# A change to a kernel

A Trainium2 kernel in raw Bass. Each change is traced through the code before it is run; then its result is given, and at the end why.

## The inputs

From the reference program:

~~~python
kernel_name = 'mk_gnn_ffn_d1_gnn_r8_d37eb0'
~~~

The reference program's inputs, by name, type and shape:

~~~text
x: float32 [6250, 256]
src: int32 [100000]
dst: int32 [100000]
L0_gnn_W1: float32 [512, 256]
L0_gnn_g1: float32 [512]
L0_gnn_b1: float32 [512]
L0_gnn_W2: float32 [256, 512]
L0_gnn_g2: float32 [256]
L0_gnn_b2: float32 [256]
L0_ffn_W1: float32 [256, 1024]
L0_ffn_b1: float32 [1024]
L0_ffn_Wg: float32 [1024, 8]
L0_ffn_bg: float32 [8]
L0_ffn_Wd: float32 [8, 1024, 256]
L0_ffn_bd: float32 [8, 256]
~~~

## The kernel

This version passes the check below. Parts that the changes do not touch are left out, as marked.

~~~python
from contextlib import ExitStack
import concourse.bass as bass
from concourse import mybir
F32, F16, I32, F32R = mybir.dt.float32, mybir.dt.float16, mybir.dt.int32, mybir.dt.float32r
I16, U8 = mybir.dt.int16, mybir.dt.uint8
ACT = mybir.ActivationFunctionType
ALU = mybir.AluOpType
AX = mybir.AxisListType
P = 128
N, C, IC, HID, NEXP, NE = 6250, 256, 512, 1024, 8, 100000
EPS = 1e-5
NT = -(-N // P)
NP_ = NT * P
LAST = N - (NT - 1) * P
KC, KI, KH = C // P, IC // P, HID // P
WIN = 5
# ... lines 17 to 25 left out
HALF = 64
WJ = -(-HALF // WIN)
# ... lines 28 to 31 left out
TPG = 17
# ... lines 33 to 59 left out
def gnn_ffn_kernel(nc, x, src, dst, w1t, g1, b1, w2t, g2, b2, fw1, fb1, fwg, fbg, fwd, fbd, out, upto=99):
    with ExitStack() as ctx:
# ... lines 62 to 75 left out
        base = 16512
# ... lines 77 to 80 left out
        m.at = at
# ... lines 82 to 96 left out
        m.rows = at("rows", m.rows_at, [P, NT, RW], F32)
        m.w1 = at("fw1_parts", m.ff_at, [P, W1ITEMS, 2, 512], F16)
        m.end = END
        take = Place(m, R5)
        def small(name, shape, dt):
            return take(name, [P, *shape], dt)
# ... lines 103 to 105 left out
        m.id32 = small("id32", [P], F32)
        m.id16 = small("id16", [P], F16)
        m.iota_r = small("iota_r", [P], F16)
        m.iota_k = small("iota_k", [KEYS + 1], F16)
        m.ones = small("ones", [P], F32)
# ... lines 111 to 131 left out
        m.gsum, m.bsum, m.hsum = small("gsum", [KH], F32), small("bsum", [KH], F32), small("hsum", [1], F32)
        spare = Place(m, R3 + 37632 + GR * BT * 4 * C)
        m.asum, m.pw_asum, m.pw_rb = spare("asum", [P, NABS], F32), spare("pw_asum", [P, KH], F32), spare("pw_rb", [P, KH], F32)
        m.pw_prod, m.pw_inv = spare("pw_prod", [P, KH], F32), spare("pw_inv", [P, KH], F32)
# ... lines 136 to 143 stand in the diff
        m.ps = ctx.enter_context(nc.psum_tensor("ps", [P, 8, 512], F32))
        m.src_pad = nc.dram_tensor("src_pad", [EPAD], I32, kind="Internal").ap()
        m.dst_pad = nc.dram_tensor("dst_pad", [EPAD], I32, kind="Internal").ap()
        m.packed = nc.dram_tensor("packed", [EPAD], I32, kind="Internal").ap()
        m.edge_rows = nc.dram_tensor("edge_rows", [NROWS, P], I32, kind="Internal").ap()
        m.xn_dram = nc.dram_tensor("xn_dram", [NP_, 2 * C], F16, kind="Internal").ap()
        m.w1_dram = nc.dram_tensor("w1_dram", [W1ITEMS, P, 2 * 512], F16, kind="Internal").ap()
        m.wd_dram = nc.dram_tensor("wd_dram", [WDITEMS, P, 2 * 512], F16, kind="Internal").ap()
# ... lines 152 to 159 left out
        args.fw1, args.fb1, args.fwg, args.fbg, args.fwd, args.fbd = fw1, fb1, fwg, fbg, fwd, fbd
# ... lines 161 to 196 left out
        last = dve.scalar_tensor_tensor(y, t, 1.5, y, ALU.add, ALU.mult)
# ... lines 198 to 202 left out
def prepare(nc, m, a):
    HP = EROWS
    NH = EW // P
    NR = -(-NG * TPG // P)
# ... lines 207 to 212 left out
    at = lambda name, off, shape, dt: m.at(name, off, shape, dt)
# ... lines 214 to 218 left out
    take = Place(m, m.r3 + 37632)
# ... lines 220 to 224 left out
    take = Place(m, m.work)
# ... lines 226 to 234 left out
    row0, wn, over = take("row0", [WP, WJ], F32), take("win_n", [WP, WJ], F32), take("over", [WP, 2], F32)
# ... lines 236 to 241 left out
    shift, scale = take("t1_shift", [P, NT], F32), take("t1_scale", [P, NT], F32)
    assert take.next <= m.work + 8192
    S = m.short_sem
    s_pad, s_dst, s_src, s_low, s_words, s_packed, s_rows, s_kept = (S("a_" + n) for n in ("pad", "dst", "src", "low", "words", "packed", "rows", "kept"))
    s_const, s_oh, s_hist, s_histS, s_cnt, s_nrow = (S("a_" + n) for n in ("const", "oh", "hist", "histS", "cnt", "nrow"))
# ... lines 247 to 260 left out
    def sync(sp):
# ... lines 262 to 273 left out
        sp.dma_start(m.edge_rows, bass.AP(m.packed.tensor, 0, [[ROW, NROWS], [1, P]])).then_inc(s_rows, 16)
        sp.dma_start(m.dst_pad.rearrange("(p n) -> p n", n=EW), dst_i[:, :]).then_inc(s_kept, 16)
        sp.dma_start(m.src_pad.rearrange("(p n) -> p n", n=EW), src_i[:, :]).then_inc(s_kept, 16)
        scales[0](nc, sp)
        with nc.allow_non_contiguous_dma("batch norm's parameters to partitions"):
            for to, par in ((m.bn_g1, a.g1), (m.bn_b1, a.b1), (m.bn_g2, a.g2), (m.bn_b2, a.b2)):
                sp.dma_start(to[:, :], par.rearrange("(f p) -> p f", p=P)).then_inc(s_par, 16)
# ... lines 281 to 318 left out
    def gpsimd(pool):
# ... lines 320 to 323 left out
        pool.affine_select(out=tri[:, :], in_=tri[:, :], compare_op=ALU.is_ge, fill=0.0,
                           base=-1, pattern=[[1, P]], channel_multiplier=-1).then_inc(s_const, 1)
# ... lines 326 to 331 left out
        for s in range(2):
            pool.affine_select(out=sel[:, :], in_=sel[:, :], compare_op=ALU.not_equal, fill=1.0,
                               base=-HALF * s, pattern=[[-WIN, WJ]], channel_multiplier=1).then_inc(s_const, 1)
# ... lines 335 to 347 left out
        for mat in (m.id32, m.id16):
            pool.affine_select(out=mat[:, :], in_=mat[:, :], compare_op=ALU.not_equal, fill=1.0,
                               base=0, pattern=[[-1, P]], channel_multiplier=1).then_inc(s_const, 1)
# ... lines 351 to 358 left out
        pool.affine_select(out=step[:, :], in_=step[:, :], compare_op=ALU.not_equal, fill=-1.0,
                           base=0, pattern=[[-1, P]], channel_multiplier=1).then_inc(s_const, 1)
        pool.memset(lastrow[:, P - 1:P], 1.0).then_inc(s_const, 1)
        pool.affine_select(out=pick[:, :], in_=pick[:, :], compare_op=ALU.is_ge, fill=0.0,
                           base=0, pattern=[[1, NR * P]], channel_multiplier=-TPG).then_inc(s_const, 1)
# ... lines 364 to 367 left out
        pool.affine_select(out=step[:, :], in_=step[:, :], compare_op=ALU.not_equal, fill=1.0,
                           base=-1, pattern=[[-1, P]], channel_multiplier=1).then_inc(s_const, 1)
        pool.affine_select(out=pick[:, :], in_=pick[:, :], compare_op=ALU.is_ge, fill=0.0,
                           base=TPG - 1, pattern=[[-1, NR * P]], channel_multiplier=TPG).then_inc(s_const, 1)
# ... lines 372 to 427 left out
    def vector(dve):
        link = chain_on(m, dve)
# ... lines 430 to 456 left out
        def count(q):
# ... lines 458 to 481 left out
        for s in range(2):
            half = slice(HALF * s, HALF * (s + 1))
# ... lines 484 to 521 left out
        spread = m.ps[:, 7, 8:8 + 2 * NR].rearrange("p (c k) -> p c k", k=2)
# ... lines 523 to 564 left out
    order, at, extra = [], [], list(range(NBUILT, NG))
# ... lines 566 to 580 left out
def window(w):
    half, j = divmod(w, WJ)
    return half, j, min(WIN, HALF - WIN * j)
def aggregate_tensors(m):
    a = Names()
    take = Place(m, m.work)
# ... lines 587 to 589 left out
    take = Place(m, x_at)
    a.idl = take("x_idl", [P, P], F16)
    a.src, a.dst = take("x_src", [P, XT], I32), take("x_dst", [P, XT], I32)
    a.loc, a.base = take("x_loc", [P, XT], F32), take("x_base", [P, 1], F32)
    a.dis, a.item = take("x_dis", [P, 1], F32), take("x_item", [P, 1], F32)
    a.blk, a.prev, a.own = take("x_blk", [P, 1], F32), take("x_prev", [P, 1], F32), take("x_own", [P, 1], F32)
    a.at, a.at_i, a.blk_i = take("x_at", [P, 1], F32), take("x_at_i", [1, 1], I32), take("x_blk_i", [1, 1], I32)
# ... lines 597 to 604 left out
    a.powers = ffn_powers(m)
    S = m.sem
    a.s_oh, a.s_build, a.s_adj = S("agg_oh"), S("agg_build"), S("agg_adj")
    a.s_dense, a.s_dhi, a.s_dev, a.s_dtp, a.s_dout = S("agg_dense"), S("agg_dhi"), S("agg_dev"), S("agg_dtp"), S("agg_dout")
    a.s_gat = [S(f"agg_gat{q}") for q in range(GR)]
    a.s_kept, a.s_back = [S(f"agg_kept{q}") for q in range(3)], [S(f"agg_back{q}") for q in range(3)]
# ... lines 611 to 617 left out
def convert(m, a, args):
# ... lines 619 to 629 left out
    def load(sp, n):
        what, i = kind(n)
        if n >= RAWR:
            if n - RAWR < NABS:
                sp.wait_ge(a.s_abs, n - RAWR + 1)
            else:
                sp.wait_ge(a.s_cvlo, n - RAWR - NABS + 1)
        if what == "abs":
            k, q = divmod(i, NEXP // 2)
            from_, to = args.fwd[2 * q:2 * q + 2, k * P:(k + 1) * P, :].rearrange("e p c -> p e c"), raw(n).rearrange("p (e c) -> p e c", c=C)
        elif what == "x":
            if i < XITEMS - 1:
                from_, to = args.x[2 * i * P:2 * (i + 1) * P, :].rearrange("(t p) c -> p t c", p=P), raw(n).rearrange("p (t c) -> p t c", c=C)
            else:
                sp.wait_ge(a.s_zero, 2)
                from_, to = args.x[(NT - 1) * P:N, :], raw(n)[:LAST, 0:C]
        elif what == "w1":
            k, half = divmod(i, 2)
            from_, to = args.fw1[k * P:(k + 1) * P, half * 512:(half + 1) * 512], raw(n)
        else:
            e, k = divmod(i, KH // 2)
            from_, to = args.fwd[e, 2 * k * P:2 * (k + 1) * P, :].rearrange("(t p) c -> p t c", p=P), raw(n).rearrange("p (t c) -> p t c", c=C)
        sp.dma_start(to, from_).then_inc(a.s_raw[n % RAWR], 16)
# ... lines 653 to 727 left out
        half, j, _ = window(2 * g + i)
        w = 2 * (k - NBUILT) + half
        dve.tensor_scalar(a.oh_r[:, n % OHR, i, :], m.iota_r[:, :], m.keyrem[:, 1, j, w:w + 1], None, ALU.is_equal)
        last = dve.tensor_scalar(a.oh_k[:, n % OHR, i, :], m.iota_k[:, :], m.keyrem[:, 0, j, w:w + 1], None, ALU.is_equal)
# ... lines 732 to 737 left out
    at = 0
    for i in range(2):
        keys = window(2 * g + i)[2] * NT
        last = pe.matmul(m.ps[:, n % 3, at:at + keys], a.oh_r[:, n % OHR, i, :], a.oh_k[:, n % OHR, i, 0:keys],
                         start=True, stop=True)
# ... lines 743 to 750 left out
    half, j, first = window(2 * g)
# ... lines 752 to 759 left out
def aggregate(nc, m, args, second, table, agg, dis, lead=None):
# ... lines 761 to 779 left out
    def again(eng, before, each, after=None):
# ... lines 781 to 849 left out
            def link(ins):
                ins.then_inc(a.x_init, 1)
                before.n += 1
                dve.wait_ge(a.x_init, before.n)
# ... lines 854 to 876 left out
            def link(ins, n):
                ins.then_inc(a.x_chain, 1)
                dve.wait_ge(a.x_chain, it * CHAIN + n)
# ... lines 880 to 1106 left out
    def link(ins):
        m.chained += 1
        ins.then_inc(m.s_chain, 1)
        dve.wait_ge(m.s_chain, m.chained)
    return link
def linear(nc, m, a):
    take = Place(m, m.work)
# ... lines 1114 to 1118 left out
    one = take("n1_one", [1, 4], F32)
    raw, raw2 = m.w1_raw, m.at("w2_raw", m.r5, [P, KI, C], F32)
    take = Place(m, m.r4)
# ... lines 1122 to 1125 left out
    S = m.middle_sem
# ... lines 1127 to 1155 left out
    with nc.Block(no_gpsimd_drain=True) as block:
# ... lines 1157 to 1253 left out
        def _(act):
# ... lines 1255 to 1284 left out
            def table_high(i, bank):
                act.wait_ge(s_mm2, i + (1 + 2))
                act.activation(m.table2[:, bass.ds(i, 1), :C].rearrange("p a c -> p (a c)"), m.ps[:, bank, 0:C], ACT.Copy,
                               scale=m.dis2[:, bass.ds(i, 1)]).then_inc(s_thi, 1)
# ... lines 1289 to 1336 left out
def finish_gnn(nc, m, a):
# ... lines 1338 to 1341 left out
    take = Place(m, m.work)
# ... lines 1343 to 1347 left out
    S = m.sem
# ... lines 1349 to 1357 left out
    def sync(sp):
        def load(q):
            t0, k = groups[q]
            at = t0 % RT
            if t0 + k < NT:
                sp.dma_start(xr[:, at:at + k, :], a.x[t0 * P:(t0 + k) * P, :].rearrange("(t p) c -> p t c", p=P)).then_inc(s_in[q % RG], 16)
            else:
                sp.dma_start(xr[:LAST, at, :], a.x[t0 * P:N, :]).then_inc(s_in[q % RG], 16)
            sp.dma_start(xnr[:, at:at + k, :], m.xn_dram[t0 * P:(t0 + k) * P, :].rearrange("(t p) c -> p t c", p=P)).then_inc(s_in[q % RG], 16)
# ... lines 1367 to 1388 left out
        link = chain_on(m, dve)
# ... lines 1390 to 1445 left out
    def scalar(act, beside):
# ... lines 1447 to 1452 left out
        def normalise(q):
            t0, k = groups[q]
            act.wait_ge(s_shift3, q + 1)
            for i in range(t0, t0 + k):
                act.activation(m.rows[:, i, 0:C], m.rows[:, i, 0:C], ACT.Identity, bias=shift3[:, i:i + 1], scale=rs3[:, i:i + 1]).then_inc(m.s_normed, 1)
# ... lines 1458 to 1491 left out
def ffn_bounds(m, a):
    raw = m.at("w1f_abs", m.r1 + 20480, [P, KC, HID], F32)
    take = Place(m, m.r1 + 28672)
    wg_abs, babs = take("wg_abs", [P, KH, NEXP], F32), take("babs", [P, KH], F32)
    S = m.short_sem
# ... lines 1497 to 1509 left out
        link = chain_on(m, dve)
# ... lines 1511 to 1516 left out
    def sums(dve):
# ... lines 1518 to 1521 left out
def ffn_powers(m):
    s_low, s_lowT, s_one, s_G = (m.sem("h_" + n) for n in ("low", "lowT", "one", "G"))
    m.s_powers = m.sem("h_powers")
    asum, rb, prod, low, one, inv = m.pw_asum, m.pw_rb, m.pw_prod, m.pw_low, m.pw_one, m.pw_inv
    def turn(pe):
        pe.wait_ge(s_low, 1)
        pe.transpose(m.ps[:1, 0, 0:P], low[:, :], m.id32[:, :])
        pe.transpose(m.ps[:1, 0, P:2 * P], m.hsum[:, :], m.id32[:, :]).then_inc(s_lowT, 1)
    def spread(pe):
        pe.wait_ge(s_one, 2)
        pe.matmul(m.ps[:, 1, 0:2], m.ones[0:1, :], one[0:1, 0:2], start=True, stop=True).then_inc(s_G, 1)
    def on_vector(dve, stage):
        link = chain_on(m, dve)
        def power(out, bound):
            link(dve.tensor_scalar(out, bound, 1e-6, 1.0 / 32768.0, ALU.max, ALU.mult))
            link(dve.reciprocal(out, out))
            link(dve.tensor_scalar(out.bitcast(I32), out.bitcast(I32), 0x7F800000, None, ALU.bitwise_and))
        def inverse(out, x):
            link(dve.tensor_scalar(out.bitcast(I32), x.bitcast(I32), -1.0, float(254 << 23), ALU.mult, ALU.add))
        if stage == 0:
# ... lines 1542 to 1547 left out
            dve.tensor_reduce(low[:, :], prod[:, :], AX.X, ALU.min).then_inc(s_low, 1)
        elif stage == 1:
            dve.wait_ge(s_lowT, 1)
            dve.tensor_reduce(one[:, 0:1], m.ps[:1, 0, 0:P], AX.X, ALU.min).then_inc(s_one, 1)
            dve.tensor_reduce(one[:, 1:2], m.ps[:1, 0, P:2 * P], AX.X, ALU.max).then_inc(s_one, 1)
        else:
# ... lines 1554 to 1561 left out
            dve.sem_inc(m.s_powers, 1)
    return turn, spread, on_vector
def ffn(nc, m, a, lead):
    m.wd = m.at("wd", m.wd_at, [P, NEXP, KH // 2, 2, 2, C], F16)
    gate(nc, m, a, lead)
# ... lines 1567 to 1573 stand in the diff
assert MAXT * P >= N + NEXP * (P - 1) - P + 1 and REG >= NP_ + P
RW = C + 4
NQ = -(-NT // QT)
NPAIR = -(-NT // 2)
CHUNKS = NQ * KH
def gate_weights(m):
    g = Names()
    take = Place(m, m.work + 6144)
# ... lines 1582 to 1586 left out
def gate(nc, m, a, lead):
    rows = m.rows
    wg, bg = m.gw.wg, m.gw.bg
    take = Place(m, m.gw.next)
# ... lines 1591 to 1606 stand in the diff
    take = Place(m, m.ff_at + 8192)
    xt_hi, xt_lo = take("q_xt_hi", [P, 2, KC, QT * P], F16), take("q_xt_lo", [P, 2, KC, QT * P], F16)
    hf = take("q_hf", [P, HFR, QT * P], F32)
# ... lines 1610 to 1622 stand in the diff
    tiles = lambda i: min(QT, NT - QT * i)
    pair_tiles = lambda p: min(2, NT - 2 * p)
    highs_by_act = lambda c: sum(n % KH not in POOL_HIGH for n in range(c))
    turns_by_act = lambda c: sum(n % KH in ACT_TURNED for n in range(c))
    logit_bank = lambda i: LB[i % 2]
    rank_cols = lambda j: slice(RANKS + j * NEXP, RANKS + (j + 1) * NEXP)
    def blank(eng, at):
# ... lines 1630 to 1638 stand in the diff
    def pair_bank(p):
        bank = 7 if p == 1 else XB
        return m.ps[:, bank, :].rearrange("p (k n) -> p k n", k=KC)[:, :, 0:pair_tiles(p) * P]
    def wait_turned(eng, c):
        if c:
            eng.wait_ge(s_aturn, turns_by_act(c))
            eng.wait_ge(s_dturn, c - turns_by_act(c))
    def room_turned(eng, i):
        if i >= 2:
            eng.wait_ge(s_hscat, 16 * QT * (i - 1))
# ... lines 1649 to 1651 left out
        return (turned[:, i % 2, 0:n, :, h, :],
                m.ps[:, TURN + c % 2, 0:n * P].rearrange("p (j b w) -> p j b w", b=4, w=32))
    x_sync, x_gpsimd, x_tensor, x_scalar, x_vector = experts(nc, m, a)
    with nc.Block(no_gpsimd_drain=True) as block:
# ... lines 1656 to 1673 stand in the diff
            x_sync(sp)
        @block.gpsimd
        def _(pool):
            pool.iota(rows[:, :, C].bitcast(I32), [[P, NT]], base=0, channel_multiplier=1).then_inc(s_const, 1)
# ... lines 1678 to 1684 stand in the diff
            pool.affine_select(out=valid[:, :], in_=valid[:, :], compare_op=ALU.is_ge, fill=0.0,
                               base=LAST - 1, pattern=[[0, 1]], channel_multiplier=-1).then_inc(s_const, 1)
            pool.iota(prow[:, C:C + 1].bitcast(I32), [[0, 1]], base=N, channel_multiplier=0).then_inc(s_const, 1)
# ... lines 1688 to 1694 stand in the diff
            for half in range(2):
                pool.wait_ge(s_sel, half + 1)
                pool.affine_select(out=own[:, :], in_=own[:, :], compare_op=ALU.not_equal, fill=1.0,
                                   base=-32 * half, pattern=[[-1, NEXP]], channel_multiplier=1).then_inc(s_sel, 1)
            def high(c):
                i, h = divmod(c, KH)
                wide = tiles(i) * P
                pool.wait_ge(s_gelu, c + 1)
# ... lines 1703 to 1714 stand in the diff
                    t = QT * i + j
                    n = P if t < NT - 1 else LAST
                    pool.indirect_dma_start(m.sorted_h if what is turned else m.sorted_rows,
                                            bass.IndirectOffsetOnAxis(ap=slot[:n, t:t + 1], axis=0),
# ... lines 1719 to 1735 stand in the diff
        @block.tensor
        def _(pe):
            def transpose(p):
                pe.wait_ge(m.s_normed, min(2 * p + 2, NT))
                if p >= 2:
                    pe.wait_ge(s_xt, p)
                bank = 7 if p == 1 else XB
                for j in range(pair_tiles(p)):
                    for k in range(KC):
                        last = pe.transpose(m.ps[:, bank, k * 2 * P + j * P:k * 2 * P + (j + 1) * P],
                                            rows[:, 2 * p + j, k * P:(k + 1) * P], m.id32[:, :])
                last.then_inc(s_tr, 1)
            def hidden(c):
                i, h = divmod(c, KH)
                wide = tiles(i) * P
                if h == 0:
                    pe.wait_ge(s_xt, min(2 * i + 2, NPAIR))
                if c >= UB:
                    pe.wait_ge(s_gelu, c - UB + 1)
                half, at = divmod(h * P, 512)
# ... lines 1756 to 1760 left out
            def turn_and_logits(c):
# ... lines 1762 to 1765 left out
                if h == 0 and i >= 2:
                    pe.wait_ge(s_lgfree, i - 1)
                    pe.wait_ge(s_slot, i - 1)
# ... lines 1769 to 1775 left out
            def ranks(i):
                n, par = tiles(i), i % 2
                pe.wait_ge(s_oh, i + 1)
                if i >= 1:
                    pe.wait_ge(s_slot, i)
                for j in range(n):
                    pe.matmul(m.ps[:, logit_bank(i), rank_cols(j)], tri[:, :], oh[:, par, j, :], start=True, stop=j == 0)
                    for b in range(j):
                        pe.matmul(m.ps[:, logit_bank(i), rank_cols(j)], ones16[:, :], oh[:, par, b, :], start=False, stop=b == j - 1)
                for j in range(n):
                    last = pe.matmul(m.ps[:, logit_bank(i), rank_cols(QT)], ones16[:, :], oh[:, par, j, :],
                                     start=j == 0, stop=j == n - 1)
                last.then_inc(s_rk, 1)
            lead.tensor(pe, {16: lambda: transpose(0), 18: lambda: transpose(1)})
            pe.wait_ge(s_const, 8)
            for c in range(CHUNKS + 6):
# ... lines 1792 to 1803 stand in the diff
            def xt_high(p):
                act.wait_ge(s_tr, p + 1)
                if p >= 4:
                    act.wait_ge(s_up, KH * (p // 2 - 1))
                act.activation(xt_hi[pair_cols(p)], pair_bank(p), ACT.Copy).then_inc(s_xthi, 1)
            def gelu(c):
# ... lines 1810 to 1814 left out
                act.activation(hf[:, c % HFR, 0:wide], m.ps[:, c % UB, 0:wide], ACT.Gelu, bias=m.b1f[:, h:h + 1],
                               scale=m.unscale[:, 0:1]).then_inc(s_gelu, 1)
            def high(c):
# ... lines 1818 to 1824 left out
                act.activation(h_hi[:, c % HRING, 0:wide], hf[:, c % HFR, 0:wide], ACT.Copy, scale=m.beta[:, h:h + 1]).then_inc(s_ahigh, 1)
            def keep_turned(c):
                if c % KH not in ACT_TURNED:
                    return
                room_turned(act, c // KH)
# ... lines 1830 to 1851 stand in the diff
            link = chain_on(m, dve)
            link(dve.memset(ones16[:, :], 1.0))
            def xt_low(p):
                dve.wait_ge(s_xthi, p + 1)
                dve.tensor_tensor(xt_lo[pair_cols(p)], pair_bank(p), xt_hi[pair_cols(p)], ALU.subtract).then_inc(s_xt, 1)
            def low(c):
# ... lines 1858 to 1865 left out
                dve.scalar_tensor_tensor(h_lo[:, c % HRING, 0:wide], hf[:, c % HFR, 0:wide], m.beta[:, h:h + 1], h_hi[:, c % HRING, 0:wide],
                                         ALU.mult, ALU.subtract).then_inc(s_low, 1)
            def keep_turned(c):
# ... lines 1869 to 1872 left out
                to, from_ = turned_views(c)
                dve.tensor_copy(to, from_).then_inc(s_dturn, 1)
            def choose(i):
                n, par = tiles(i), i % 2
                t = slice(0, n)
                def lk(ins, k):
                    ins.then_inc(s_choose, 1)
                    dve.wait_ge(s_choose, i * 7 + k)
                dve.wait_ge(s_mix, KH * (i + 1))
                if i >= 1:
                    dve.wait_ge(s_pow, i)
# ... lines 1884 to 1889 left out
                dve.sem_inc(s_lgfree, 1)
                dve.sem_inc(s_now, 1)
# ... lines 1892 to 1896 left out
                dve.tensor_copy(oh[:, par, t, :], ohf[:, par, t, :]).then_inc(s_oh, 1)
            def place(i):
                n, par = tiles(i), i % 2
                t = slice(0, n)
                def lk(ins, k):
                    ins.then_inc(s_place, 1)
                    dve.wait_ge(s_place, i * 4 + k)
                dve.wait_ge(s_rk, i + 1)
# ... lines 1905 to 1907 left out
                lk(dve.tensor_tensor(run[:, :], run[:, :], m.ps[:, logit_bank(i), rank_cols(QT)], ALU.add), 3)
                lk(dve.tensor_reduce(slotf[:, t], rk[:, t, :], AX.X, ALU.add), 4)
                dve.tensor_copy(slot[:, QT * i:QT * i + n], slotf[:, t]).then_inc(s_slot, 1)
            def probability(i):
# ... lines 1912 to 1920 stand in the diff
                link(dve.tensor_scalar(g_up[:, :].bitcast(I32), m.inv_g[0:64, :].bitcast(I32), -1.0, float(254 << 23), ALU.mult, ALU.add))
                link(dve.tensor_scalar(bd_parts[:, :], bd[:, :], g_up[:, 0:1], None, ALU.mult))
                lower = slice(32, 32 + NEXP)
                link(dve.scalar_tensor_tensor(bd_parts[lower, :], bd[lower, :], g_up[lower, 0:1], bd_parts[lower, :].bitcast(F32),
                                              ALU.mult, ALU.subtract))
                dve.wait_ge(s_scat, 16 * 2 * QT)
                dve.tensor_tensor(m.bd_rows[:, :, :], bd_parts[:, :].bitcast(F32).unsqueeze(1).to_broadcast([64, NEXP, C]),
                                  own[:, :].unsqueeze(2).to_broadcast([64, NEXP, C]), ALU.mult).then_inc(m.s_bdp, 1)
                dve.tensor_copy(m.ones_r[:, :], m.ones[0:64, :]).then_inc(m.s_bdp, 1)
            def first():
                for p in range(2):
# ... lines 1932 to 1943 stand in the diff
                    choose(i - 1)
                if h == 4 and 0 <= i - 1 < NQ:
                    place(i - 1)
                if c == 7 * KH + 3:
# ... lines 1948 to 1976 stand in the diff
def experts(nc, m, a):
# ... lines 1978 to 1993 stand in the diff
            for q in range(BODY):
                step(BODY * k + q, q, k, None)
        k = MAXT // BODY - 1
        for q in range(BODY):
            step(BODY * k + q, q, k, BODY * k + q)
# ... lines 1999 to 2021 stand in the diff
            pool.indirect_dma_start(a.out, bass.IndirectOffsetOnAxis(ap=r[:, q, C:C + 1].bitcast(I32), axis=0),
                                    outt[:, q % HB, :], None, bounds_check=N - 1, oob_is_err=False).then_inc(s_st[q % HB], 16)
        for s in s_st:
            pool.wait_ge(s, 16 * (MAXT // HB))
    def tensor(pe):
        pe.sem_inc(s_down, HB)
        pe.wait_ge(m.s_wd, 16 * NEXP // 2)
        pe.wait_ge(m.s_tab, 1)
        pe.wait_ge(m.s_bdp, 2)
        def step(i, q, k, n):
# ... lines 2032 to 2036 left out
            pe.wait_ge(s_low, i + (HB + 1))
            for c in range(KH):
                for h, half in ((h_hi, 0), (h_hi, 1), (h_lo, 0)):
                    last = pe.matmul(acc, h[:, q % HB, c, :], w[:, c // 2, half, c % 2, :], start=False, stop=h is h_lo and c == KH - 1)
            last.then_inc(s_down, 1)
        walk(pe, step)
# ... lines 2043 to 2049 stand in the diff
            if n is None or n + 2 < MAXT:
                high(i + 2, (q + 2) % BODY)
            act.wait_ge(s_row[q], k * 16 + 16)
            act.wait_ge(s_out, i + 1)
            act.activation(x1t[:, q % HB, :], r[:, q, 0:C], ACT.Identity, bias=r[:, q, C + 2:C + 3], scale=r[:, q, C + 1:C + 2])
            act.wait_ge(s_down, i + (HB + 1))
            act.activation(part[:, q % HB, :], m.ps[:, q % HB, 0:C], ACT.Copy, scale=r[:, q, C + 3:C + 4]).then_inc(s_part, 1)
        for i in range(2):
# ... lines 2058 to 2072 stand in the diff
                              h_hi[:, q % HB, :, :].rearrange("p k (b w) -> p k b w", b=4), ALU.subtract).then_inc(s_low, 1)
        for i in range(2):
            turn(i, i, 64)
        walk(dve, step)
# ... lines 2077 to 2098 left out
~~~

## The check

Each version is built for the chip and then run in the instruction-level simulator with its race detector on. The run must end, and the outputs must be finite and agree with the reference within bounds. A version can fail by a data race, a semaphore race, a deadlock, NaN or inf, wrong values, a read of memory that it has not written, or a refusal by the build. The simulator fills memory that was never written with NaN and refuses most reads of bytes that still belong to an earlier tile.

## Change 1, to the kernel above

~~~diff
--- before.py
+++ after.py
@@ -136,8 +136,8 @@
         m.pw_low, m.pw_one = spare("pw_low", [P, 1], F32), spare("pw_one", [1, 2], F32)
         assert spare.next <= R5
         m.reg_base = small("reg_base", [NEXP], F32)
-        m.tile_row = small("tile_row", [64], I32)
-        m.tile_exp = small("tile_exp", [64], I32)
+        m.tile_tab = small("tile_tab", [2, 64], I32)
+        m.tile_row, m.tile_exp = m.tile_tab[:, 0, :], m.tile_tab[:, 1, :]
         m.stats1 = small("stats1", [KI, NSB, 6], F32)
         m.stats2 = m.at("stats2", R5 + take.next - R5 - KI * NSB * 24, [P, KC, NT, 6], F32)
         m.work = take.next
@@ -1567,7 +1567,7 @@
 QT, HFR, HRING = 4, 4, 6
 UB = 3
 LATER = 3
-POOL_HIGH = (2,)
+POOL_HIGH = (3,)
 ACT_TURNED = (1, 3, 5, 7)
 REG = 6400
 MAXT = 56
@@ -1591,16 +1591,17 @@
     tri, ones16 = take("tri", [P, P], F16), take("ones16", [P, P], F16)
     prio, run = take("prio", [P, NEXP], F32), take("run", [P, NEXP], F32)
     mx = take("mx", [P, QT], F32)
-    now, euler, powers = take("now", [P, QT, NEXP], F32), take("euler", [P, QT, NEXP], F32), take("powers", [P, QT, NEXP], F32)
+    now, powers = take("now", [P, QT, NEXP], F32), take("powers", [P, QT, NEXP], F32)
     total = take("total", [P, QT], F32)
     sc, best = take("sc", [P, QT, NEXP], F32), take("best", [P, QT], F32)
     oh, ohf = take("oh", [P, 2, QT, NEXP], F16), take("ohf", [P, 2, QT, NEXP], F32)
     rk, slotf, slot = take("rk", [P, QT, NEXP], F32), take("slotf", [P, QT], F32), take("slot", [P, NT], I32)
     valid = take("valid", [P, 1], F32)
-    padi, prow = take("padi", [1, NEXP], I32), take("prow", [P, RW], F32)
-    tv, tb, nt, nti = take("tv", [1, 64], F32), take("tb", [1, NEXP], F32), take("nt", [1, NEXP], F32), take("nti", [1, NEXP], I32)
-    te, tr_, tf = take("te", [1, 64], F32), take("tr_", [1, 64], F32), take("tf", [1, 64], F32)
-    tb2 = take("tb2", [1, NEXP], F32)
+    prow = take("prow", [P, RW], F32)
+    tv, count_i, count = take("tv", [64, 1], F32), take("count_i", [64, NEXP], I32), take("count", [64, NEXP], F32)
+    sums = take("sums", [64, 2, 4 + NEXP], F32)
+    limit, after, mine = take("limit", [64, NEXP], F32), take("after", [64, NEXP], F32), take("mine", [64, NEXP], F32)
+    before, most, table = take("before", [64, 1], F32), take("most", [64, 1], F32), take("table", [64, 2], F32)
     bd, bd_parts, own = take("bd", [64, C], F32), take("bd_parts", [64, C], F32R), take("own", [64, NEXP], F32)
     m.ones_r, g_up = take("ones_r", [64, P], F32R), take("g_up", [64, 1], F32)
     m.bd_rows = m.at("bd_rows", m.rows_at, [64, NEXP, C], F32R)
@@ -1610,13 +1611,12 @@
     h_hi, h_lo = take("q_h16_hi", [P, HRING, QT * P], F16), take("q_h16_lo", [P, HRING, QT * P], F16)
     turned = take("turned", [P, 2, QT, 4, KH, 32], F32)
     assert take.next <= m.r5 + 9120
-    tq, tw = (hf[0:1, q, :].rearrange("a (e t) -> a e t", t=64) for q in range(2))
     S = m.sem
     s_tr, s_xthi, s_xt, s_up, s_gelu, s_ahigh, s_phigh, s_low, s_mix = (S("q_" + n) for n in (
         "tr", "xthi", "xt", "up", "gelu", "ahigh", "phigh", "low", "mix"))
     s_aturn, s_dturn, s_hscat = S("q_aturn"), S("q_dturn"), S("q_hscat")
-    (s_const, s_oh, s_rk, s_slot, s_scat, s_init, s_choose, s_place, s_lgfree, s_pads, s_now, s_pow, s_prob, s_padded) = (S("i_" + n) for n in (
-        "const", "oh", "rk", "slot", "scat", "init", "choose", "place", "lgfree", "pads", "now", "pow", "prob", "padded"))
+    (s_const, s_oh, s_rk, s_slot, s_scat, s_init, s_choose, s_place, s_lgfree, s_now, s_pow, s_prob, s_padded, s_table, s_tableT) = (S("i_" + n) for n in (
+        "const", "oh", "rk", "slot", "scat", "init", "choose", "place", "lgfree", "now", "pow", "prob", "padded", "table", "tableT"))
     m.s_wd, m.s_tab, m.s_bdp = S("i_wd"), S("i_tab"), S("i_bdp")
     s_bd0, s_bd, s_sel = S("i_bd0"), S("i_bd"), S("i_sel")
     LB, XB, TURN, RANKS = (3, 5), 4, 6, 256
@@ -1630,9 +1630,6 @@
         eng.dma_start(m.sorted_h[at, :].rearrange("p (b c) -> p b c", c=C),
                       prow[:, 0:C].unsqueeze(1).to_broadcast([P, HID // C, C])).then_inc(s_padded, 16)
         eng.dma_start(m.sorted_rows[at, :], prow[:, :]).then_inc(s_padded, 16)
-    def fill(eng, experts):
-        for e in experts:
-            blank(eng, bass.ds(eng.value_load(padi[0:1, e:e + 1], min_val=e * REG, max_val=e * REG + NP_), P))
     def pair_cols(p):
         i, half = divmod(p, 2)
         return (slice(None), i % 2, slice(None), slice(half * 2 * P, (half * 2 + pair_tiles(p)) * P))
@@ -1656,18 +1653,16 @@
         @block.sync
         def _(sp):
             lead.sync(sp)
+            sp.wait_ge(s_const, 8)
+            for e in range(NEXP + 1):
+                blank(sp, slice(e * REG, e * REG + P))
+            sp.wait_ge(s_bd0, 1)
+            for half in range(2):
+                sp.dma_start(bd[32 * half:32 * half + NEXP, :], a.fbd).then_inc(s_bd, 16)
             for e in range(0, NEXP, 2):
                 n = KH // 2
                 sp.dma_start(m.wd[:, e:e + 2, :, :, :, :].rearrange("p e k h t c -> p (e k) (h t c)"),
                              m.wd_dram[e * n:(e + 2) * n, :, :].rearrange("n p f -> p n f")).then_inc(m.s_wd, 16)
-            sp.wait_ge(s_bd0, 1)
-            for half in range(2):
-                sp.dma_start(bd[32 * half:32 * half + NEXP, :], a.fbd).then_inc(s_bd, 16)
-            sp.wait_ge(s_const, 8)
-            blank(sp, slice(NEXP * REG, NEXP * REG + P))
-            sp.wait_ge(s_pads, 1)
-            fill(sp, range(0, NEXP // 2))
-            sp.wait_ge(s_padded, 32 * (NEXP + 1))
             sp.wait_ge(s_hscat, 16 * NT)
             sp.wait_ge(s_scat, 16 * NT)
             sp.wait_ge(m.s_tab, 1)
@@ -1678,7 +1673,7 @@
             pool.memset(tri[:, :], 1.0).then_inc(s_init, 1)
             pool.memset(prow[:, :], 0.0).then_inc(s_init, 1)
             pool.memset(valid[:, :], 1.0).then_inc(s_init, 1)
-            pool.memset(euler[:, :, :], 2.718281828459045).then_inc(s_init, 1)
+            pool.memset(sums[:, :, :], 0.0).then_inc(s_init, 1)
             pool.wait_ge(s_init, 4)
             pool.affine_select(out=tri[:, :], in_=tri[:, :], compare_op=ALU.is_ge, fill=0.0,
                                base=-1, pattern=[[1, P]], channel_multiplier=-1).then_inc(s_const, 1)
@@ -1688,7 +1683,7 @@
             pool.iota(prio[:, :], [[-1, NEXP]], base=NEXP, channel_multiplier=0, allow_small_or_imprecise_dtypes=True).then_inc(s_const, 1)
             for t in (run, m.reg_base):
                 pool.iota(t[:, :], [[REG, NEXP]], base=0, channel_multiplier=0, allow_small_or_imprecise_dtypes=True).then_inc(s_const, 1)
-            pool.iota(tv[:, :], [[1, 64]], base=0, channel_multiplier=0, allow_small_or_imprecise_dtypes=True).then_inc(s_const, 1)
+            pool.iota(tv[:, :], [[0, 1]], base=0, channel_multiplier=1, allow_small_or_imprecise_dtypes=True).then_inc(s_const, 1)
             pool.wait_ge(s_const, 8)
             pool.memset(bd[:, :], 0.0).then_inc(s_bd0, 1)
             pool.memset(own[:, :], 0.0).then_inc(s_sel, 1)
@@ -1703,12 +1698,6 @@
                 if c >= HRING:
                     pool.wait_ge(s_mix, c - HRING + 1)
                 pool.tensor_scalar(h_hi[:, c % HRING, 0:wide], hf[:, c % HFR, 0:wide], m.beta[:, h:h + 1], None, ALU.mult).then_inc(s_phigh, 1)
-            def power(i):
-                n = tiles(i)
-                pool.wait_ge(s_now, i + 1)
-                if i >= 1:
-                    pool.wait_ge(s_prob, i)
-                pool.tensor_tensor(powers[:, 0:n, :], euler[:, 0:n, :], now[:, 0:n, :], ALU.pow).then_inc(s_pow, 1)
             def scatter(i, what, s_done):
                 pool.wait_ge(s_slot, i + 1)
                 for j in range(tiles(i)):
@@ -1719,17 +1708,17 @@
                                             turned[:n, i % 2, j, :, :, :].rearrange("p b k w -> p (b k w)") if what is turned else rows[:n, t, :],
                                             None).then_inc(s_done, 16)
             lead.gpsimd(pool, {})
-            for i in range(NQ + 2):
+            for i in range(NQ + 1):
                 for h in POOL_HIGH:
                     if i < NQ:
                         high(KH * i + h)
-                if 0 <= i - 2:
-                    pool.wait_ge(s_prob, i - 1)
-                    scatter(i - 2, rows, s_scat)
-                if 0 <= i - 1 < NQ:
-                    power(i - 1)
-                    wait_turned(pool, min(KH * i, CHUNKS))
+                if i == 1:
+                    pool.wait_ge(s_padded, 32 * (NEXP + 1))
+                if i >= 1:
+                    wait_turned(pool, KH * i)
                     scatter(i - 1, turned, s_hscat)
+                    pool.wait_ge(s_prob, i)
+                    scatter(i - 1, rows, s_scat)
             pool.wait_ge(s_hscat, 16 * NT)
             pool.wait_ge(s_scat, 16 * NT)
             x_gpsimd(pool)
@@ -1792,12 +1781,16 @@
                 i, h = divmod(c, KH)
                 if c < CHUNKS:
                     hidden(c)
-                if h in (1, 5) and 2 * i + 2 + h // 4 < NPAIR:
+                if h in (0, 4) and 2 * i + 2 + h // 4 < NPAIR:
                     transpose(2 * i + 2 + h // 4)
                 if LATER <= c < CHUNKS + LATER:
                     turn_and_logits(c - LATER)
                 if h == 5 and 0 <= i - 1 < NQ:
                     ranks(i - 1)
+            pe.wait_ge(s_table, 1)
+            for k in range(2):
+                last = pe.transpose(m.ps[0:1, XB, 64 * k:64 * k + 64], table[:, k:k + 1], m.id32[0:64, 0:64])
+            last.then_inc(s_tableT, 1)
             x_tensor(pe)
         @block.scalar
         def _(act):
@@ -1830,22 +1823,28 @@
                 act.wait_ge(s_mix, c + 1)
                 to, from_ = turned_views(c)
                 act.activation(to, from_, ACT.Copy).then_inc(s_aturn, 1)
+            def power(i):
+                n = tiles(i)
+                act.wait_ge(s_now, i + 1)
+                if i >= 1:
+                    act.wait_ge(s_prob, i)
+                act.activation(powers[:, 0:n, :], now[:, 0:n, :], ACT.Tanh, scale=0.5).then_inc(s_pow, 1)
             def first():
                 for p in range(2):
                     xt_high(p)
             lead.scalar(act, {6: first})
-            for c in range(CHUNKS + LATER):
+            for c in range(CHUNKS + KH):
                 i, h = divmod(c, KH)
                 if c < CHUNKS:
                     gelu(c)
                 if 1 <= c <= CHUNKS:
                     high(c - 1)
-                if h in (2, 6) and 2 * i + 2 + h // 4 < NPAIR:
+                if h in (0, 4) and 2 * i + 2 + h // 4 < NPAIR:
                     xt_high(2 * i + 2 + h // 4)
-                if c >= LATER:
+                if h == 5 and 0 <= i - 1 < NQ:
+                    power(i - 1)
+                if LATER <= c < CHUNKS + LATER:
                     keep_turned(c - LATER)
-            act.wait_ge(s_pads, 1)
-            fill(act, range(NEXP // 2, NEXP))
             x_scalar(act)
         @block.vector
         def _(dve):
@@ -1912,9 +1911,39 @@
                 n = tiles(i)
                 t = slice(0, n)
                 dve.wait_ge(s_pow, i + 1)
+                link(dve.tensor_scalar(powers[:, t, :], powers[:, t, :], -1.0, 1.0, ALU.mult, ALU.add))
+                link(dve.reciprocal(powers[:, t, :], powers[:, t, :]))
                 link(dve.tensor_reduce(total[:, t], powers[:, t, :], AX.X, ALU.add))
+                link(dve.tensor_scalar(total[:, t], total[:, t], 2.0, -float(NEXP), ALU.mult, ALU.add))
                 link(dve.reciprocal(total[:, t], total[:, t]))
                 dve.tensor_scalar(rows[:, QT * i:QT * i + n, C + 3], total[:, t], m.inv_g[:, 0:1], None, ALU.mult).then_inc(s_prob, 1)
+            def tile_table():
+                ends = slice(4, 4 + NEXP)
+                every = slice(0, 64)
+                link(dve.scalar_tensor_tensor(count_i[:, :], run[every, :], float(P - 1), m.reg_base[every, :], ALU.add, ALU.subtract))
+                dve.scalar_tensor_tensor(limit[:, :], run[every, :], -float(P), m.reg_base[every, :], ALU.add, ALU.subtract)
+                link(dve.tensor_scalar(count_i[:, :], count_i[:, :], 7, None, ALU.arith_shift_right))
+                link(dve.tensor_copy(count[:, :], count_i[:, :]))
+                of = count[:, :]
+                for k, by in enumerate((1, 2, 4)):
+                    if k == 0:
+                        dve.tensor_copy(sums[:, 0, 4:5], count[:, 0:1])
+                        link(dve.tensor_tensor(sums[:, 0, 5:4 + NEXP], count[:, 1:], count[:, 0:NEXP - 1], ALU.add))
+                    else:
+                        link(dve.tensor_tensor(sums[:, k % 2, ends], sums[:, 1 - k % 2, ends], sums[:, 1 - k % 2, 4 - by:4 - by + NEXP], ALU.add))
+                link(dve.tensor_scalar(after[:, :], sums[:, 0, ends], tv[:, 0:1], None, ALU.is_le, ALU.add, accum_out=table[:, 1:2]))
+                dve.tensor_scalar(limit[:, :], limit[:, :], 0.0, None, ALU.max)
+                link(dve.tensor_tensor(after[:, :], after[:, :], count[:, :], ALU.mult))
+                dve.tensor_scalar(mine[:, :], m.iota_k[every, 0:NEXP], table[:, 1:2], None, ALU.is_equal)
+                link(dve.tensor_reduce(before[:, :], after[:, :], AX.X, ALU.add))
+                link(dve.tensor_tensor(mine[:, :], mine[:, :], limit[:, :], ALU.mult))
+                link(dve.tensor_reduce(most[:, :], mine[:, :], AX.X, ALU.add))
+                link(dve.tensor_tensor(before[:, :], tv[:, :], before[:, :], ALU.subtract))
+                link(dve.tensor_scalar(before[:, :], before[:, :], float(P), most[:, 0:1], ALU.mult, ALU.min))
+                link(dve.scalar_tensor_tensor(table[:, 0:1], table[:, 1:2], float(REG), before[:, :], ALU.mult, ALU.add))
+                dve.tensor_scalar(table[:, 1:2], table[:, 1:2], float(NEXP - 1), None, ALU.min).then_inc(s_table, 1)
+                dve.wait_ge(s_tableT, 1)
+                dve.tensor_copy(m.tile_tab[0:1, :, :].rearrange("p a t -> p (a t)"), m.ps[0:1, XB, 0:128]).then_inc(m.s_tab, 1)
             def bias_parts():
                 dve.wait_ge(s_bd, 32)
                 dve.wait_ge(s_sel, 3)
@@ -1932,12 +1961,15 @@
                     xt_low(p)
             lead.vector(dve, {22: first})
             dve.wait_ge(s_const, 8)
+            xt_low(2)
             for c in range(CHUNKS + 7):
                 i, h = divmod(c, KH)
                 if c < CHUNKS:
                     low(c)
-                if h in (2, 6) and 2 * i + 2 + h // 4 < NPAIR:
-                    xt_low(2 * i + 2 + h // 4)
+                if h == 3 and 2 * i + 3 < NPAIR:
+                    xt_low(2 * i + 3)
+                if h == 7 and 2 * i + 4 < NPAIR:
+                    xt_low(2 * i + 4)
                 if 2 <= c < CHUNKS + 2:
                     keep_turned(c - 2)
                 if h == 1 and 0 <= i - 1 < NQ:
@@ -1948,29 +1980,7 @@
                     bias_parts()
                 if h == 6 and 0 <= i - 1:
                     probability(i - 1)
-            dve.tensor_copy(padi[:, :], run[0:1, :]).then_inc(s_pads, 1)
-            link(dve.tensor_tensor(nt[:, :], run[0:1, :], m.reg_base[0:1, :], ALU.subtract))
-            link(dve.tensor_scalar(nt[:, :], nt[:, :], float(P - 1), None, ALU.add))
-            link(dve.tensor_copy(nti[:, :], nt[:, :]))
-            link(dve.tensor_scalar(nti[:, :], nti[:, :], 7, None, ALU.arith_shift_right))
-            link(dve.tensor_copy(nt[:, :], nti[:, :]))
-            of = nt
-            for to, by in ((tb, 1), (tb2, 2), (tb, 4)):
-                link(dve.tensor_copy(to[:, 0:by], of[:, 0:by]))
-                link(dve.tensor_tensor(to[:, by:NEXP], of[:, by:NEXP], of[:, 0:NEXP - by], ALU.add))
-                of = to
-            link(dve.tensor_tensor(tq[:, :, :], tv[:, :].unsqueeze(1).to_broadcast([1, NEXP, 64]),
-                                   tb[:, :].unsqueeze(2).to_broadcast([1, NEXP, 64]), ALU.is_ge))
-            link(dve.tensor_tensor(tw[:, :, :], tq[:, :, :], nt[:, :].unsqueeze(2).to_broadcast([1, NEXP, 64]), ALU.mult))
-            link(dve.tensor_reduce(te[:, :], tq[:, :, :].rearrange("a e t -> a t e"), AX.X, ALU.add))
-            link(dve.tensor_reduce(tr_[:, :], tw[:, :, :].rearrange("a e t -> a t e"), AX.X, ALU.add))
-            link(dve.tensor_tensor(tr_[:, :], tv[:, :], tr_[:, :], ALU.subtract))
-            link(dve.tensor_scalar(tf[:, :], te[:, :], float(REG), None, ALU.mult))
-            link(dve.scalar_tensor_tensor(tr_[:, :], tr_[:, :], float(P), tf[:, :], ALU.mult, ALU.add))
-            link(dve.tensor_scalar(tr_[:, :], tr_[:, :], float(NEXP * REG), None, ALU.min))
-            link(dve.tensor_copy(m.tile_row[0:1, :], tr_[:, :]))
-            link(dve.tensor_scalar(te[:, :], te[:, :], float(NEXP - 1), None, ALU.min))
-            dve.tensor_copy(m.tile_exp[0:1, :], te[:, :]).then_inc(m.s_tab, 1)
+            tile_table()
             x_vector(dve)
 BODY = 8
 HB = BODY // 2
@@ -1978,16 +1988,16 @@
     take = Place(m, m.rows_at + 4 * NEXP * C)
     r = take("in_rows", [P, BODY, RW], F32)
     x1t, part, outt = (take(n, [P, HB, C], F32) for n in ("x1_rows", "part_rows", "out_rows"))
-    kept = take("kept", [P, HB, HID], F32)
+    back = take("back", [P, HB, 4, KH, 32], F32)
     assert take.next <= m.ff_at
     take = Place(m, m.ff_at + 8192)
-    back = take("back", [P, HB, 4, KH, 32], F32)
+    kept = take("kept", [P, BODY, HID], F32)
     h_hi, h_lo = take("h16_hi", [P, HB, KH, P], F16), take("h16_lo", [P, HB, KH, P], F16)
     assert take.next <= m.r5 + 9120
     S = m.sem
     s_turn, s_high, s_low, s_down, s_part, s_out, s_used = (S("j_" + n) for n in ("turn", "high", "low", "down", "part", "out", "used"))
     s_row = [S(f"j_row{q}") for q in range(BODY)]
-    s_kept = [S(f"j_kept{q}") for q in range(HB)]
+    s_kept = [S(f"j_kept{q}") for q in range(BODY)]
     s_st = [S(f"j_st{q}") for q in range(HB)]
     def walk(eng, step):
         with eng.Fori(0, MAXT // BODY - 1) as k:
@@ -1999,23 +2009,24 @@
     def by_chunk(t):
         return t.rearrange("p b k w -> p k b w")
     def sync(sp):
-        def load(i, q, k):
-            at = sp.value_load(m.tile_row[0:1, bass.ds(i, 1)], min_val=0, max_val=NEXP * REG)
-            sp.wait_ge(s_turn, i + 1)
+        for i in range(MAXT):
+            q = i % BODY
+            at = sp.value_load(m.tile_row[0:1, i:i + 1], min_val=0, max_val=NEXP * REG)
+            if i >= BODY:
+                sp.wait_ge(s_turn, i - BODY + 1)
             from_ = m.sorted_h[bass.ds(at, P), :].rearrange("(b t) (h w) -> h t b w", t=32, h=4)
             for h in range(4):
-                sp.dma_start(kept[32 * h:32 * h + 32, q % HB, :].rearrange("p (b w) -> p b w", b=4), from_[h]).then_inc(s_kept[q % HB], 16)
-            sp.wait_ge(s_used, i + 1)
+                sp.dma_start(kept[32 * h:32 * h + 32, q, :].rearrange("p (b w) -> p b w", b=4), from_[h]).then_inc(s_kept[q], 16)
+            if i >= BODY:
+                sp.wait_ge(s_used, i - BODY + 1)
             sp.dma_start(r[:, q, :], m.sorted_rows[bass.ds(at, P), :]).then_inc(s_row[q], 16)
-        walk(sp, lambda i, q, k, n: load(i, q, k))
     def gpsimd(pool):
-        pool.sem_inc(s_used, 4)
         pool.sem_inc(s_out, HB)
         for i in range(MAXT):
             q = i % BODY
             if i >= HB:
                 pool.wait_ge(s_st[q % HB], 16 * (i // HB))
-            pool.sem_inc(s_used, 1)
+                pool.sem_inc(s_used, 1)
             pool.wait_ge(s_part, i + (HB + 1))
             pool.tensor_tensor(outt[:, q % HB, :], part[:, q % HB, :], x1t[:, q % HB, :], ALU.add).then_inc(s_out, 1)
             pool.wait_ge(s_out, i + (HB + 1))
@@ -2043,7 +2054,7 @@
     def scalar(act):
         act.sem_inc(s_part, HB)
         def high(i, q):
-            act.wait_ge(s_turn, i + (HB + 1))
+            act.wait_ge(s_turn, i + 1)
             act.wait_ge(s_down, i + 1)
             act.activation(h_hi[:, q % HB, :, :].rearrange("p k (b w) -> p k b w", b=4), by_chunk(back[:, q % HB, :, :, :]), ACT.Copy).then_inc(s_high, 1)
         def step(i, q, k, n):
@@ -2058,15 +2069,14 @@
             high(i, i)
         walk(act, step)
     def vector(dve):
-        dve.sem_inc(s_turn, HB)
         dve.sem_inc(s_low, HB)
         def turn(i, q, uses):
-            dve.wait_ge(s_kept[q % HB], uses)
+            dve.wait_ge(s_kept[q], uses)
             dve.wait_ge(s_low, i + 1)
-            dve.transpose(back[:, q % HB, :, :, :].rearrange("p b k w -> p (b k w)"), kept[:, q % HB, :]).then_inc(s_turn, 1)
+            dve.transpose(back[:, q % HB, :, :, :].rearrange("p b k w -> p (b k w)"), kept[:, q, :]).then_inc(s_turn, 1)
         def step(i, q, k, n):
             if n is None or n + 2 < MAXT:
-                turn(i + 2, (q + 2) % BODY, k * 128 + 64 * ((q + 2) // HB + 1))
+                turn(i + 2, (q + 2) % BODY, k * 64 + 64 * ((q + 2) // BODY + 1))
             dve.wait_ge(s_high, i + 1)
             dve.wait_ge(s_down, i + 1)
             dve.tensor_tensor(h_lo[:, q % HB, :, :].rearrange("p k (b w) -> p k b w", b=4), by_chunk(back[:, q % HB, :, :, :]),
~~~

### Trace

1. Hunks in order.
- `tile_tab` [2,64] I32 replaces two [64] tiles, with views.
- `POOL_HIGH` goes from 2 to 3.
- Gate tiles: `euler`, `padi`, `tb`, `te` and others go; `sums`, `count_i`, `limit`, `table` and others come.
- Semaphores: `s_pads` goes; `s_table` and `s_tableT` come.
- `fill` goes; SP blanks nine fixed blocks, and the `m.wd` loads move later.
- Pool: memset of `sums`, `tv` as [64,1], no pow, scatters reordered.
- PE: transposes at h 0 and 4, then two table transposes into bank 4.
- ACT: `power` by Tanh, new `xt_high` places, longer loop.
- DVE: new `probability`, `tile_table`, `xt_low` places.
- Experts: `kept` has 8 slots and changes regions with `back`; SP is unrolled; `s_turn` and `s_used` offsets change.

2. Space. The first gate region sheds 128+32+256+32·3+768+32 = 1312 bytes and gains 384, so it shrinks. In experts the region at `ff_at + 8192` holds 32768+8192+8192 = 49152 bytes. The gate puts 4096+4096+8192+6144+6144+32768 = 61440 there under the same assert bound. `back` takes the old `kept` size, 16384. Everything fits.

3. Can expert loads overwrite live gate data? `kept` covers xt, hf, h_hi, h_lo and the first 4096 bytes of `turned`. SP first waits `s_hscat`, `s_scat` at 16*NT and `m.s_tab`. `m.s_tab` follows `s_tableT`, which PE raises after its last matmul, and matmuls complete in order. `back` lies over `rows`; DVE writes it only after `s_kept` ≥ 64, whose DMAs follow SP's `s_scat` wait. Ordered.

4. Blanks. SP waits `s_const` 8. The shown increments are rows, tri, valid, prow, prio, run, reg_base and tv: eight. Nine blanks of two DMAs give 288, and pool waits `32 * (NEXP + 1)` = 288 at i=1 before its first scatter. The scattered rows therefore land after the blanks.

5. Does anything read unblanked padding now? NT=49, LAST=106, NQ=13. `limit` = max(count−128, 0). A tile of an expert starts at min(128·t, limit). Count 300 gives starts 0, 128, 172, all within written rows. Count 50 gives start 0, with rows 50..127 blank. Beyond the total, `table[:,1]`=8, `mine` is all zero, and the row is 8·6400, the blank block. Tiles needed are at most 49+7=56. No unwritten DRAM is read.

6. Table arithmetic. `count_i` = (run+127−base)>>7, exact. Prefix: k=0 writes columns 4 to 11 with step 1; k=1 adds columns 2..9; k=2 adds 0..7; columns 0..3 are zero from the memset, which completes before the later `s_const` increments. The result is in sums[:,0], the slot read next. `is_le` against `tv` counts finished experts, with the accumulator in `table[:,1]`. `before` = tile − tiles before, times 128, min `most`. Unlinked writes (`limit`, `mine`, column 4 of `sums`) are each followed by a linked later DVE instruction before their read. The maximum 51200 is exact in fp32. `m.iota_k`'s fill is in lines left out.

7. Table transposes: in [64,1], identity [64,64], out [1,64] at bank 4 columns 0 and 64. DVE's last read of bank 4, `xt_low(24)`, precedes `s_table`. DVE reads after `s_tableT`. The table transposes' PSUM operands belong to PE and DVE only. Clean.

8. Softmax. exp(x) = 2/(1−tanh(x/2)) − 1. Summed over eight, this is 2·Σ − 8, as coded. `now` should be at most 0 if it holds logits minus their maximum (lines left out), so 1−t lies in [1,2) and nothing divides by zero. `power(i)` waits `s_now` i+1 and `s_prob` i; DVE rewrites `now` after `s_pow`. Each slot is ordered.

9. Could the xt schedule deadlock? c=0: PE hidden(0), transpose(2) waits `s_xt` ≥ 2; ACT gelu(0), xt_high(2); DVE xt_low(2), then low(0). c=3: DVE low(3), then xt_low(3) waits ACT c=4, which waits PE c=4; PE needs low(0) for its c=3 turn. Middle, block i: DVE at 8i+7 waits PE's transpose(2i+4) at 8i+8, where hidden needs `s_xt` ≥ 2i+4, met by xt_low(2i+3) at 8i+3. gelu(8i+8) needs hf slot 8i+4, already consumed if the ring wait is as its size suggests. End: xt_low(23) and (24) fall in block 10. No cycle.

10. Pool order. Iteration i: high(8i+3), turned up to 8i (ACT at 8i+2), slot from place(i−1) at DVE 8i+4, prob at 8i+6. The next pool high, 8i+11, lies beyond that. The room for `turned` needs scatter(i−2), issued an iteration earlier. Last: i=13, `wait_turned` 104; PE ranks(12) at 109 of 110; power(12) at 109 of 112; probability(12) at 110 of 111. All are reached. `bias_parts` at block 7 waits 128 of `s_scat`; the rows it covers are tiles 0..7, and the rows scatters issued by then are again 0..5, as before.

11. Expert counts. SP load 8 waits `s_turn` ≥ 1, turn(0). `s_used` ≥ 1 comes at pool i=4 after store 0. DVE turn(2) waits 64; turn(8), k=0 q=6, waits 0+64·2=128; turn(55) in k=6 waits 384+64=448 = 7·64. ACT high(0) waits `s_turn` 1. `turn` waits `s_low` i+1, so `back` slot i−4 is read. Slots hold.

12. SP unrolls 56 `value_load`s. Would registers run out? The Trainium skill does not say how many there are or whether they are reused. This stays an open build risk.

13. Step 5 has a consequence: starts 128 and 172 overlap, so tokens 172..255 are stored to `a.out` twice. Pool waits only `s_st[q % HB]` for the store four tiles back, so two neighbouring indirect stores to the same rows are unordered; the Trainium skill's DMA page says one queue does not order writes. Both carry the same token through the same weights, so the bytes agree and values cannot go wrong. Whether the detector counts it depends on how it treats data-dependent rows. The earlier code had indirect scatters beside unordered SP blanks in the same DRAM tensors, so whole-tensor tracking is not used; exact tracking would flag this.

14. Weighing: no certain fault in counts, space or arithmetic. The riskiest access is the doubled store to `a.out`, harmless in value, which no line orders. Next is register use. The forecast leans to a pass, with a data race as the main alternative; for read safety, the line that closes the riskiest new read is pool's `s_padded` wait.

Verdict before the run: it passes the check (chance of passing: 63 in 100).

### Result

The version failed with a data race.

~~~text
RaceCondition: Single-core race (core 0)
WRITE(out) without proper synchronization with prior op WRITE(out) that updates j_st2 to 32, but this WRITE only waited on j_st2 >= 16 since its last clear or decrement (1 increments before that are not counted). Both are SDMA packets (numbered per (queue, engine) ring, over the whole run, in the order their producers registered them): prior is packet #849 on SWDGE queue 0 (qPoolDynamic) engine 15; current is packet #850 on SWDGE queue 0 (qPoolDynamic) engine 0: different SDMA engines of one queue, and nothing but a waited semaphore orders packets across engines. Remedy: wait the earlier DMA's [cut]
Prior Instruction I-19449 :  PL DMACopy out=[dt.float32@out_set:[[256, 6250], [1, 256]]] in=[dt.float32@out_rows_16868_set+512:[[1024, 128], [1, 256]], dt.int32@in_rows_16865_set+1816:[[2080, 128], [1, 1]], R[Pool_val_6249_19447]] queue=qPoolDynamic mode=Copy oob_is_err=False cce_op=AluOpType.bypass single_packet=False ant_dge_precooked=False  update:S[j_st2]+=16
Current Instruction I-19457 :  PL DMACopy out=[dt.float32@out_set:[[256, 6250], [1, 256]]] in=[dt.float32@out_rows_16868_set+768:[[1024, 128], [1, 256]], dt.int32@in_rows_16865_set+2076:[[2080, 128], [1, 1]], R[Pool_val_6249_19455]] queue=qPoolDynamic mode=Copy oob_is_err=False cce_op=AluOpType.bypass single_packet=False ant_dge_precooked=False  update:S[j_st3]+=16
~~~

## Trying a fix

Step 13 found it. `j_st2` reaching 32 is tile 6's store, on engine 15; the current one, tile 7's on engine 0, waited only 16 there. A clamped tile overlaps only its predecessor, so each store needs that completion. The message's remedy is cut.

~~~diff
--- before.py
+++ after.py
@@ -2031,4 +2031,6 @@
             pool.tensor_tensor(outt[:, q % HB, :], part[:, q % HB, :], x1t[:, q % HB, :], ALU.add).then_inc(s_out, 1)
             pool.wait_ge(s_out, i + (HB + 1))
+            if i >= 1:
+                pool.wait_ge(s_st[(i - 1) % HB], 16 * ((i - 1) // HB + 1))
             pool.indirect_dma_start(a.out, bass.IndirectOffsetOnAxis(ap=r[:, q, C:C + 1].bitcast(I32), axis=0),
                                     outt[:, q % HB, :], None, bounds_check=N - 1, oob_is_err=False).then_inc(s_st[q % HB], 16)
~~~

Before tile 7's store, pool now waits `s_st[2]` for 16*(6//4+1) = 32, the full count of tile 6's store. The same holds for every neighbouring pair. The awaited store is already issued, so no cycle arises, and no space or increment changes. What remains is a later fault hidden by the stop at tile 7, such as wrong values or an expert-ring count; steps 5, 6 and 11 make that unlikely. Chance of passing: 86 in 100.

The patched version passed the check.

The run confirms that the neighbour's completion was the missing order. The patched version was not run on a chip. "each store needs that completion" is too wide: only an expert's clamped last tile shares rows with the tile before, though which tiles those are depends on the counts found at run time. The patch cures the overlap but also orders every other neighbouring pair of stores, so no two output stores may be in flight together. It keeps every line of the change.

## Why change 1 failed

The Trainium skill's DMA page says that two DMAs through one engine are not ordered and nothing orders them across engines; only the full completion count does. Before the change, unclamped starts kept tiles apart, and `fill` put index N behind each expert's rows, which `bounds_check=N - 1` drops. The race is real on a chip too, though by the code's arithmetic either order leaves the right row; this was not run on one.

The trace in hindsight. Step 13 reached the exact pair and ended with "exact tracking would flag this". Step 14 then called the store "harmless in value, which no line orders", and leaned to a pass with a data race as the main alternative.

The assumption left unchecked was that the detector might not follow data-dependent rows, or that equal bytes might excuse the overlap. The message names the two indirect stores, so data-dependent rows are followed. The stated check fails a version for a data race and names no exception for equal bytes. The overlap needs only one expert with more than 128 rows and a count that is not a multiple of 128. With 6250 tokens over eight experts some expert has at least 782, so this is close to unavoidable.

Step 14's "no certain fault in counts, space or arithmetic" is not refuted: the fault was in ordering, which its next sentence names but does not count as certain. Step 5 judged the clamp only for reads and left the second store of rows 172 to 255 until step 13. Step 12's fear about registers does not hold in the simulator's build: the patched version keeps the 56 unrolled loads and passes.

To carry over. When a change replaces padding by tiles clamped back onto written rows, follow each repeated row to its store. Two DMA stores of one row need an order between them, such as a semaphore wait, under this check, even when their bytes are equal.
